# A change to a kernel

A Trainium2 kernel in raw Bass. Each change is traced through the code before it is run; then its result is given, and at the end why.

## The inputs

From the reference program:

~~~python
kernel_name = 'mk_gnn_ffn_d2_gnn_r32_cc86c4'
~~~

The reference program's inputs, by name, type and shape:

~~~text
x: float32 [256, 512]
src: int32 [4352]
dst: int32 [4352]
edge_attr_512: float32 [4352, 512]
L0_gnn_W: float32 [512, 512]
L0_gnn_b: float32 [512]
L0_gnn_diffusion_weights: float32 [4]
L0_ffn_Wr: float32 [512, 4]
L0_ffn_br: float32 [4]
L0_ffn_Wgate: float32 [4, 512, 4]
L0_ffn_bgate: float32 [4, 4]
L0_ffn_W1: float32 [16, 512, 64]
L0_ffn_W3: float32 [16, 512, 64]
L0_ffn_W2: float32 [16, 64, 512]
L1_gnn_path_coeffs: float32 [64]
L1_gnn_path_indices: int32 [64, 3]
L1_ffn_controller: float32 [512, 16, 4]
L1_ffn_f1: float32 [512, 16, 4, 32]
L1_ffn_f2: float32 [16, 4, 32, 512]
~~~

## The kernel

This version passes the check below. Parts that the changes do not touch are left out, as marked.

~~~python
import concourse.bass as bass
from concourse import mybir
from contextlib import ExitStack
def graph_and_experts(nc, x, src, dst, edge, gnn_w, gnn_b, diff_w, wr, br, wgate, bgate,
                      w1, w3, w2, coef, paths, ctrl, f1, f2, out):
    F32, BF16, I32 = mybir.dt.float32, mybir.dt.bfloat16, mybir.dt.int32
    ALU, ACT, AX = mybir.AluOpType, mybir.ActivationFunctionType, mybir.AxisListType
    P = 128
    N, D = x.shape
    H = N // P
    KC = D // P
    E = src.shape[0]
    T = E // P
    NP = coef.shape[0]
    U = 32
    NS = D // U
    G = wr.shape[1]
    EX = wgate.shape[1]
    HC = w2.shape[0] // P
    STEPS = diff_w.shape[0] - 1
    TG = 16
    NG = N // TG
    ES = ctrl.shape[1]
    FC = f2.shape[0] // P
    EQ = ES // FC
    FE = P // EQ
    PH = P // TG
    ROWQ = 4
    RQ = P // ROWQ
    EQX = EX // ROWQ
    QF = FC // EQ
    GR = 32 // TG
    NR = P // 32
    BLOCKS = [10, 14, 10]
    FIRST = [0, 10, 24]
    KEPT = [8, 6, 4]
    PT = 4
    PE_TILES = 8
    PT2 = [k - PT for k in KEPT]
    ROW_PATHS = -(-NP // 3)
    COL_PATHS = -(-NP // 6)
    assert NS ** 6 <= 2 ** 24
    LEAD, REST_LEAD = 6, 11
    NB = len(BLOCKS)
    QT = -(-PE_TILES // 4)
    BMAX = max(BLOCKS)
    LATE = FIRST[2]
    SLOTS = 12
    OWN_SLOTS, XN_SLOTS, PART_SLOTS = 5, 2, 3
    DR = 5
    BEHIND = 14
    DIRECT = [0, 8, 0]
    FREE_SLOTS = 2
    SPLIT = 8
    KEPT_AT = BLOCKS[2] - KEPT[2] - (BLOCKS[2] - SPLIT)
    SPLIT_ROWS = 2
    OH_A, OH_B = 7, 9
    STEP_W = N + 2
    assert sum(BLOCKS) == T and STEPS == 3
    with ExitStack() as ctx:
        def sb(name, shape, dt=F32):
            return ctx.enter_context(nc.sbuf_tensor(name, shape, dt))
        def sem(name):
            return ctx.enter_context(nc.semaphore(name))
        psum = ctx.enter_context(nc.psum_tensor("psum", [P, 8 * 512], F32))
        bank = [psum[:, i * 512:(i + 1) * 512] for i in range(8)]
        def product_sums(room, n, k):
            b = room.bitcast(mybir.dt.uint8).rearrange("p (s e) -> p s e", e=4 * n)
            return b[:, bass.ds(k, 1), :].rearrange("p o e -> p (o e)").bitcast(F32)
        def path_sums(k):
            return product_sums(psum[:, 4 * 512:], PT * U, k)
        def more_sums(b, k):
            return product_sums(psum[:, 0:NS * PT2[b] * U], PT2[b] * U, k)
# ... lines 74 to 96 left out
        xn_rows = nc.dram_tensor("xn_rows", [N, D], F32, kind="Internal").ap()
        big = sb("big", [P, (2 * BLOCKS[0] + BLOCKS[1] + BLOCKS[1] - KEPT[1]) * D + T * STEP_W // 2 + 2 * T + 3 * NP])
        prod = sb("prod", [P, OWN_SLOTS, BMAX, U])
        dst_oh = sb("dst_oh", [P, DR, N])
        xparts = sb("xparts", [P, 3, H, D], BF16)
        ident = sb("ident", [P, P])
        iota_w = sb("iota_w", [P, STEP_W], BF16)
        iota_b = iota_w[:, 0:N]
        node_id = sb("node_id", [P, H])
        zero_b = sb("zero_b", [P, P], BF16)
        tie = sb("tie", [P, P])
        take = carve(sb("row_room", [P, EQ + P // EQ + 2 * PH + GR + 2 * P])[:])
# ... lines 109 to 121 left out
        def extra_slots(room, n):
            return room[:, 0:n * BMAX * U].rearrange("p (s t u) -> p s t u", s=n, u=U)
# ... lines 124 to 129 left out
        def slot(n):
            return slots[n % SLOTS]
        def direct(b, p):
            return p < DIRECT[b]
# ... lines 134 to 140 left out
        x1g = [take([BLOCKS[0], D]), take([BLOCKS[1], D])]
        late_sums = take([BLOCKS[1] - KEPT[1], D])
        sum_room = [take([BLOCKS[0], D]), late_sums]
        step_room = take([T * STEP_W], BF16)
        steps = step_room.rearrange("p (t n) -> p t n", n=STEP_W)
        dst_ohb = step_room[:, 0:T * N].rearrange("p (t n) -> p t n", n=N)
        idx_i = take([2, T], I32)
        path_i = take([NP, 3], I32)[0:1]
        kept_sums = [sum_room[0][:, 0:KEPT[0], :], x1g[1][:, 0:KEPT[1], :], sum_room[0][:, 0:KEPT[2], :]]
        rest_sums = [sum_room[0][:, KEPT[0]:, :], sum_room[1], sum_room[0][:, KEPT[2]:, :]]
        take = carve(x1g[1].rearrange("p t f -> p (t f)"))
        sum_parts = take([SPLIT, 3, D], BF16)
# ... lines 153 to 201 left out
        def load_words(engine, lo, n):
            regs = [engine.alloc_register(f"{engine.engine.name}_word{load_words.made + i}") for i in range(n)]
            load_words.made += n
            engine.load(regs, path_w[0:1, lo:lo + n])
            return [engine.snap(r, donate=True, min_val=0, max_val=NS ** 6 - 1) for r in regs]
        load_words.made = 0
        def moved(engine, value, top):
            reg = engine.alloc_register(f"{engine.engine.name}_moved{load_words.made}")
            load_words.made += 1
            engine.reg_mov(reg, value)
            return engine.snap(reg, donate=True, min_val=0, max_val=top)
        def move_word(engine, words, i):
            words[i] = moved(engine, words[i], NS ** 6 - 1)
        def column(word, field):
            v = word
            if field:
                v = v // NS ** field
            if field < 5:
                v = v % NS
            return nc.s_assert_within(v, 0, NS - 1,
                                      skip_runtime_bounds_check_because="segment numbers are below the segments")
        def segment(ap, seg):
            b = ap.bitcast(mybir.dt.uint8).rearrange("p t (s u) -> p t s u", u=4 * U)
            return b[:, :, bass.ds(seg, 1), :].rearrange("p t o u -> p t (o u)").bitcast(mybir.dt.float32)
        def first_column(words, p):
            return column(words[p % ROW_PATHS], 2 * (p // ROW_PATHS))
        def out_column(words, p):
            return column(words[p % ROW_PATHS], 2 * (p // ROW_PATHS) + 1)
        def single_column(words, p):
            return column(words[p // 6], p % 6)
        def scatter_order(b):
            tiles = [FIRST[b] + i % BLOCKS[b] for i in range(KEPT[b], KEPT[b] + BLOCKS[b])]
            return [(FIRST[b] + i, t) for i, t in enumerate(tiles)]
        def tile_sums(b, t):
            i = t - FIRST[b]
            return kept_sums[b][:, i, :] if i < KEPT[b] else rest_sums[b][:, i - KEPT[b], :]
        def scatter_paths(b):
            n = BLOCKS[b - 1] if b else 0
            return [1 + i * (NP - 4) // n for i in range(n)]
        scatter_tile = {n: t for b in range(NB) for n, t in scatter_order(b)}
        split_tiles = [t for _, t in scatter_order(NB - 1)][BLOCKS[NB - 1] - SPLIT:]
        def gather_bank(t):
            return bank[(0, 1, 2, 4, 5, 6, 7, 3)[t % 8]]
        def sum_banks(b):
            return [4, 5, 6, 7] + list(range(PT2[b]))
        def banks_before(b):
            return sum(len(sum_banks(i)) for i in range(b))
        def rows_bank(q, h):
            return bank[(6, 7, 0, 1, 2, 3, 4, 5)[H * q + h]]
        def y_rows(i):
            k, r = divmod(i, NR)
            return yT[:, 2 * k:2 * k + 2].rearrange("p k c (h r n) -> p h (k c) r n", h=H, r=NR)[:, :, :, r, :]
        def f2_sb(c):
            return f2_lo[:, c, :] if c < 6 else f2_hi[:, c - 6, :]
        x_in, idx_in, w_in, w1_in, w3_in, w2_in = (sem(n) for n in
                                                   ("x_in", "idx_in", "w_in", "w1_in", "w3_in", "w2_in"))
        edge_in = [sem(f"edge_in{b}") for b in range(NB)]
        ctrl_in, f1_in, f2_in, f2b_in, small_in, stored = (sem(n) for n in ("ctrl_in", "f1_in", "f2_in", "f2b_in", "small_in", "stored"))
        bias_in, path_in, packed = sem("bias_in"), sem("path_in"), sem("packed")
        made = sem("made")
        const = sem("const")
        chain = sem("chain")
        var_ready, root_ready = sem("var_ready"), sem("root_ready")
        xn_ready, xn_act, centred = sem("xn_ready"), sem("xn_act"), sem("centred")
        xnT_ps, xnT_a, xnT_v = sem("xnT_ps"), sem("xnT_a"), sem("xnT_v")
        idx_ready, onehot = sem("idx_ready"), sem("onehot")
        steps_v, steps_a, dst_hot = sem("steps_v"), sem("steps_a"), sem("dst_hot")
        shift_v, shift_a = sem("shift_v"), sem("shift_a")
        h_ps, h_ready = sem("h_ps"), sem("h_ready")
        bc_ps, bc_copied, src_made = sem("bc_ps"), sem("bc_copied"), sem("src_made")
        cnt_ps, link_ready, sym_ps, adj_ready = (sem(n) for n in ("cnt_ps", "link_ready", "sym_ps", "adj_ready"))
        cmat_ready, s2_ps, s3_ps, series_ready, series2_ready = (
            sem(n) for n in ("cmat_ready", "s2_ps", "s3_ps", "series_ready", "series2_ready"))
        diff_ps, relu_done = sem("diff_ps"), sem("relu_done")
        logit_ps, route_in, exp_done, tw_ready, twT_ps, twT_ready = (
            sem(n) for n in ("logit_ps", "route_in", "exp_done", "tw_ready", "twT_ps", "twT_ready"))
        up_ps, gated, hid, tw_ps, hid_w, down_ps, x2_ready = (
            sem(n) for n in ("up_ps", "gated", "hid", "tw_ps", "hid_w", "down_ps", "x2_ready"))
        part_a, part_r = sem("part_a"), sem("part_r")
        gat_ps, gathered, gathered_odd = sem("gat_ps"), sem("gathered"), sem("gathered_odd")
        mults, sums, psums = sem("mults"), sem("sums"), sem("psums")
        cleared = [sem(f"cleared{b}") for b in range(NB)]
        block_ps, block_out = sem("block_ps"), sem("block_out")
        scattered, x3_ready = sem("scattered"), sem("x3_ready")
        half_done = sem("half_done")
        hi_done, left_done, mid_done, lo_done = (sem(n) for n in ("hi_done", "left_done", "mid_done", "lo_done"))
        lg_ps, perm_ready, pt_ps, bd_ready, y_ps, y_even = (
            sem(n) for n in ("lg_ps", "perm_ready", "pt_ps", "bd_ready", "y_ps", "y_even"))
        y_odd = sem("y_odd")
        pf_ps, back_ready, in_ps, bd_made, rows_ps, rows_h0, rows_h1, fin = (
            sem(n) for n in ("pf_ps", "back_ready", "in_ps", "bd_made", "rows_ps", "rows_h0", "rows_h1", "fin"))
        xn_out, scaled, dst_made = sem("xn_out"), sem("scaled"), sem("dst_made")
        row_in = [sem(f"row_in{b}") for b in range(NB)]
        rows_hi, rows_left, rows_mid, rows_lo = (sem(n) for n in ("rows_hi", "rows_left", "rows_mid", "rows_lo"))
        bd_ready_a, fin_lo = sem("bd_ready_a"), sem("fin_lo")
        sel_ready, row_masks, res_ps = sem("sel_ready"), sem("row_masks"), sem("res_ps")
        hid_made, hidT_ps = sem("hid_made"), sem("hidT_ps")
        block = ctx.enter_context(nc.Block())
        def by_vector(t):
            return t % 3 == 2
        def halves(ap):
            return ap.rearrange("(h p) f -> p h f", p=P)
        def rows(ap):
            return ap.rearrange("(c p) n -> p c n", p=P)
        edge_v = edge.rearrange("(p t) f -> p t f", p=P)
        @block.sync
        def _(sp):
            sp.dma_start(idx_i[:, 0], src.rearrange("(p t) -> p t", p=P)).then_inc(idx_in, 16)
            sp.dma_start(idx_i[:, 1], dst.rearrange("(p t) -> p t", p=P)).then_inc(idx_in, 16)
            sp.dma_start(xs[:], halves(x)).then_inc(x_in, 16)
            sp.dma_start(w_sb, rows(gnn_w)).then_inc(w_in, 16)
            sp.dma_start(bias_b, gnn_b.rearrange("(o n) -> o n", o=1).broadcast_to([P, D])).then_inc(bias_in, 16)
            sp.dma_start(dw_b, diff_w.rearrange("(o n) -> o n", o=1).broadcast_to([P, STEPS + 1])).then_inc(bias_in, 16)
            sp.dma_start(route_bias[:, 0:G], br.rearrange("(o n) -> o n", o=1).broadcast_to([P, G])).then_inc(small_in, 16)
            sp.dma_start(route_bias[:, G:], bgate.rearrange("(o n) -> o n", o=1).broadcast_to([P, EX])).then_inc(small_in, 16)
            sp.dma_start(w_cat[:, :, 0:G], rows(wr)).then_inc(small_in, 16)
            sp.dma_start(w_cat[:, :, G:], rows(wgate)).then_inc(small_in, 16)
            sp.dma_start(coef_b[:], coef.rearrange("(o n) -> o n", o=1).broadcast_to([P, NP])).then_inc(small_in, 16)
            sp.dma_start(path_i, paths.rearrange("(o n) k -> o n k", o=1)).then_inc(path_in, 16)
            sp.dma_start(w1_sb, rows(w1)).then_inc(w1_in, 16)
            sp.dma_start(w3_sb, rows(w3)).then_inc(w3_in, 16)
            sp.dma_start(w2_sb, rows(w2)).then_inc(w2_in, 16)
            for b in range(NB - 1):
                t = FIRST[b]
                sp.dma_start(edges[:, t:t + BLOCKS[b], :], edge_v[:, t:t + BLOCKS[b], :]).then_inc(edge_in[b], 16)
            for h in range(H):
                sp.wait_ge(xn_ready, H + h + 2)
                sp.dma_start(xn_rows[h * P:(h + 1) * P, :], xn[:, h, :]).then_inc(xn_out, 16)
            for i, t in enumerate(range(LATE, T, 2)):
                sp.wait_ge(mults, 20 + 8 * i)
                sp.dma_start(edges[:, t:t + 2, :], edge_v[:, t:t + 2, :]).then_inc(edge_in[NB - 1], 16)
            sp.wait_ge(mults, NP * (NB - 1))
            sp.dma_start(ctrl_sb, rows(ctrl)).then_inc(ctrl_in, 16)
            w = f1.shape[1] // 2
            for i in range(2 * KC):
                sp.wait_ge(mults, NP * (NB - 1) + 4 + 5 * i)
                sp.dma_start(f1_sb[:, i // 2, i % 2 * w:(i % 2 + 1) * w], rows(f1)[:, i // 2, i % 2 * w:(i % 2 + 1) * w])\
                    .then_inc(f1_in, 16)
            for i in range(0, 6, 2):
                sp.wait_ge(mults, NP * (NB - 1) + 44 + 3 * i)
                sp.dma_start(f2_lo[:, i:i + 2, :], rows(f2)[:, i:i + 2, :]).then_inc(f2_in, 16)
            sp.wait_ge(mults, NP * NB)
            sp.dma_start(f2_hi, rows(f2)[:, 6:FC, :]).then_inc(f2b_in, 16)
            for i, (h, lo, hi) in enumerate(((0, 0, D), (1, 0, D // 2), (1, D // 2, D))):
                sp.wait_ge(fin, i + 1)
                sp.dma_start(halves(out)[:, h, lo:hi], xs[:, h, lo:hi]).then_inc(stored, 16)
            sp.wait_ge(stored, 16 * 3)
        @block.gpsimd
        def _(pool):
            def eye_of(ap, base, made_at):
                pool.wait_ge(made, made_at)
                return nc.gpsimd.affine_select(out=ap, in_=ap, compare_op=ALU.not_equal, fill=1.0, base=base,
                                               pattern=[[-1, ap.shape[-1]]], channel_multiplier=1)
            nc.gpsimd.memset(ident[:], 0.0).then_inc(made, 1)
            nc.gpsimd.memset(ident_b, 0.0).then_inc(made, 1)
            nc.gpsimd.memset(eye, 0.0).then_inc(made, 1)
            nc.gpsimd.memset(zero_b[:], 0.0).then_inc(const, 1)
            nc.gpsimd.iota(iota_w[:], pattern=[[1, STEP_W]], base=0, channel_multiplier=0,
                           allow_small_or_imprecise_dtypes=True).then_inc(const, 1)
            nc.gpsimd.iota(node_id[:], pattern=[[P, H]], base=0, channel_multiplier=1,
                           allow_small_or_imprecise_dtypes=True).then_inc(const, 1)
            nc.gpsimd.memset(eps[:], 1e-5).then_inc(const, 1)
            eye_of(ident[:], 0, 1).then_inc(const, 1)
# ... lines 365 to 375 left out
            def gather_rows(b):
# ... lines 377 to 380 left out
                for i in range(0 if b else PE_TILES, BLOCKS[b]):
                    if b == 1 and i >= 4:
                        pool.wait_ge(mults, 4 * (i - 3))
                    if b == 2 and i >= 2:
                        pool.wait_ge(mults, NP + 3 * (i - 1))
                    nc.gpsimd.indirect_dma_start(
# ... lines 387 to 394 left out
            nc.gpsimd.iota(tie[:].rearrange("p (g t) -> p g t", t=TG), pattern=[[0, PH], [1, TG]], base=0,
                           channel_multiplier=0, allow_small_or_imprecise_dtypes=True).then_inc(sel_ready, 1)
            se_v = select.rearrange("k (c g e) -> k c g e", g=PH, e=EQ)
            for h in range(H):
# ... lines 399 to 406 left out
        def _(act):
            def root_of_variance(n, h):
                act.wait_ge(var_ready, H * n + h + 1)
                nc.scalar.activation(root[:, h:h + 1], mv[:, h, 1:2], ACT.Sqrt, bias=eps[:]).then_inc(root_ready, 1)
            def normalise_first(n, of):
                act.wait_ge(centred, n)
                nc.scalar.activation(xn[:, 0, :], of[:, 0, :], ACT.Identity, bias=shift[:], scale=rstd[:, 0:1]).then_inc(xn_act, 1)
            def copy_xnT(stage, to, h):
                act.wait_ge(xnT_ps, (0, 2, 5)[stage] + h + 1)
                chunks = KC if stage == 0 or h == 0 else KC // 2
                nc.scalar.activation(to[:, 0:chunks, h * P:(h + 1) * P],
                                     bank[h][:, 0:chunks * P].rearrange("p (c n) -> p c n", n=P), ACT.Copy).then_inc(xnT_a, 1)
            act.wait_ge(const, 4)
            def copy_broadcast(lo, hi):
                for q in range(lo, hi):
                    n = min(4, PE_TILES - 4 * q) * P
                    act.wait_ge(bc_ps, q + 1)
                    nc.scalar.activation(src_bc[:, q * 512:q * 512 + n], bank[6 + q % 2][:, 0:n], ACT.Copy)\
                        .then_inc(bc_copied, 1)
            nc.scalar.activation(root[:, H:H + 1], eps[:], ACT.Sqrt)
            scalar_tiles = [t for t in range(T) if not by_vector(t)]
            def make_steps(lo, hi):
                for t in scalar_tiles[lo:hi]:
                    nc.scalar.activation(steps[:, t, :], iota_w[:], ACT.Sign, bias=idx_f[:, 2, t:t + 1], scale=-1.0)\
                        .then_inc(steps_a, 1)
            act.wait_ge(idx_ready, 3)
            make_steps(0, 8)
            for h in range(H):
                root_of_variance(0, h)
            copy_broadcast(0, 2)
            make_steps(8, 12)
            for h in range(H):
                copy_xnT(0, xnT, h)
            make_steps(12, T)
            copy_broadcast(2, QT)
            act.wait_ge(cnt_ps, 1)
            nc.scalar.activation(shifted[:, 0, :], bank[4][:, 1:N + 1], ACT.Copy).then_inc(shift_a, 1)
            act.wait_ge(xnT_a, 2)
            for h in range(H):
                act.wait_ge(diff_ps, h + 1)
                nc.scalar.activation(xn[:, h, :], bank[6 + h], ACT.Relu, scale=rinv[:, h, :]).then_inc(relu_done, 1)
            root_of_variance(1, 0)
            normalise_first(1, xs)
            root_of_variance(1, 1)
            for h in range(H):
                copy_xnT(1, xnT, h)
            act.wait_ge(route_in, 1)
            nc.scalar.activation(small[:, 0:40], small[:, 0:40], ACT.Exp).then_inc(exp_done, 1)
            for c in range(HC):
                act.wait_ge(up_ps, c + 1)
                if c >= 2:
                    act.wait_ge(hid, c - 1)
                nc.scalar.activation(gate[c % 2], bank[2 + c % 4][:, 0:N], ACT.Silu).then_inc(gated, 1)
            act.wait_ge(packed, 3)
            words = load_words(act, ROW_PATHS, COL_PATHS)
            act.wait_ge(dst_hot, T)
            for n in range(DR):
                nc.scalar.activation(dst_oh[:, n, :], dst_ohb[:, scatter_tile[n], :], ACT.Copy).then_inc(dst_made, 1)
            nc.scalar.activation(root[:, H:H + 1], eps[:], ACT.Sqrt)
            for h in range(H):
                root_of_variance(2, h)
                act.wait_ge(xn_ready, H + h + 2)
                nc.scalar.activation(xparts[:, 0, h, :], xn[:, h, :], ACT.Copy).then_inc(part_a, 1)
                act.wait_ge(part_r, 2 * h + 1)
                nc.scalar.activation(xparts[:, 1, h, :], rest[:, h, :], ACT.Copy).then_inc(part_a, 1)
            def copy_gathered(t):
                act.wait_ge(gat_ps, t + 1)
                nc.scalar.activation(x1g[0][:, t, :], gather_bank(t), ACT.Copy).then_inc(gathered, 1)
            def one_hot(n):
                act.wait_ge(scattered, n - DR + 1)
                nc.scalar.activation(dst_oh[:, n % DR, :], dst_ohb[:, scatter_tile[n], :], ACT.Copy).then_inc(dst_made, 1)
            def scattered_at(n):
                b = max(i for i in range(NB) if FIRST[i] <= n)
                return NP * (b + 1) + scatter_paths(b + 1)[n - FIRST[b]]
            def scale(n):
                b, p = n // NP, n % NP
                if p == DIRECT[b]:
                    act.wait_ge(edge_in[b], 16 if b < NB - 1 else 16 * (BLOCKS[b] // 2))
                if b and (p % 6 == 0 or p == DIRECT[b]):
                    move_word(act, words, p // 6)
                if n == FREE_SLOTS:
                    act.wait_ge(xn_out, 16 * H)
                if n == FREE_SLOTS + XN_SLOTS:
                    act.wait_ge(part_r, 2 * H)
                if n == OWN_SLOTS + XN_SLOTS:
                    act.wait_ge(gat_ps, PE_TILES)
                if n >= SLOTS:
                    act.wait_ge(psums, n + 1 - SLOTS)
                    act.wait_ge(sums, n + 1 - SLOTS)
                nc.scalar.activation(slot(n)[:, 0:BLOCKS[b], :],
                                     segment(edges[:, FIRST[b]:FIRST[b] + BLOCKS[b], :], single_column(words, p)),
                                     ACT.Copy, scale=coef_b[:, p:p + 1]).then_inc(scaled, 1)
            def copy_sums(b, lo, hi):
                if b >= 2:
                    act.wait_ge(scattered, FIRST[b - 1])
                for i, q in enumerate(sum_banks(b)[lo:hi], lo):
                    act.wait_ge(block_ps, banks_before(b) + i + 1)
                    if i < PT:
                        nc.scalar.activation(
                            kept_sums[b][:, 0:PT, i * P:(i + 1) * P].rearrange("p t (k u) -> p k t u", u=U),
                            bank[q].rearrange("p (k t u) -> p k t u", t=PT, u=U), ACT.Copy).then_inc(block_out, 1)
                    else:
                        w = D // PT2[b]
                        nc.scalar.activation(
                            kept_sums[b][:, PT:KEPT[b], (i - PT) * w:(i - PT + 1) * w].rearrange("p t (k u) -> p k t u", u=U),
                            bank[q].rearrange("p (k t u) -> p k t u", t=PT2[b], u=U), ACT.Copy).then_inc(block_out, 1)
            act.wait_ge(small_in, 16 * 5)
            for n in range(FREE_SLOTS + XN_SLOTS):
                scale(n)
            for t in range(0, PE_TILES, 2):
                copy_gathered(t)
            for n in range(FREE_SLOTS + XN_SLOTS, NP * NB):
                b, p = n // NP, n % NP
                if b == 1 and p == 0:
                    copy_sums(0, 0, 8)
                if b == 2 and p == 0:
                    act.wait_ge(scattered, FIRST[1])
                    for i in range(BLOCKS[b] - KEPT[b]):
                        nc.scalar.activation(rest_sums[b][:, i, :], zero_b[:, 0:1].broadcast_to([P, D]), ACT.Copy)\
                            .then_inc(cleared[b], 1)
                for m in range(DR, T - SPLIT):
                    if scattered_at(m - DR) + BEHIND == n:
                        one_hot(m)
                if not direct(b, p):
                    scale(n)
                if b == 2 and p == LEAD - 1:
                    copy_sums(1, 0, PT)
                if b == 2 and p == REST_LEAD - 1:
                    copy_sums(1, PT, 8)
            for m in range(DR, T - SPLIT):
                if scattered_at(m - DR) + BEHIND >= NP * NB:
                    one_hot(m)
            act.wait_ge(sums, NP * NB)
            act.wait_ge(scattered, FIRST[2])
            kept_banks = len(sum_banks(NB - 1))
            for i in range(SPLIT + 1):
                if i == KEPT_AT:
                    act.wait_ge(block_out, banks_before(NB))
                if i < SPLIT:
                    nc.scalar.activation(sum_parts[:, i, 0, :], tile_sums(NB - 1, split_tiles[i]), ACT.Copy).then_inc(hi_done, 1)
                if i:
                    act.wait_ge(left_done, i)
                    nc.scalar.activation(sum_parts[:, i - 1, 1, :], tile_sums(NB - 1, split_tiles[i - 1]), ACT.Copy)\
                        .then_inc(mid_done, 1)
                    if i < KEPT_AT:
                        copy_sums(NB - 1, (i - 1) * kept_banks // (KEPT_AT - 1), i * kept_banks // (KEPT_AT - 1))
            def keep_x3(h):
                if h:
                    act.wait_ge(xn_ready, 2 * H + 2)
                nc.scalar.activation(xs[:, h, :], bank[2 + h], ACT.Copy).then_inc(x3_ready, 1)
            root_of_variance(3, 0)
            normalise_first(2, psum[:, 2 * 512:4 * 512].rearrange("p (h d) -> p h d", h=H))
            root_of_variance(3, 1)
            for h in range(H):
                copy_xnT(2, xnT2, h)
            for h in range(H):
                keep_x3(h)
            act.wait_ge(row_masks, 3)
            act.wait_ge(pt_ps, GR)
            nc.scalar.activation(perm_r[:, :, :, 1, :].rearrange("p h c e -> p (h c) e"),
                                 bank[6][:, 0:P].rearrange("p (c e) -> p c e", e=EQ), ACT.Copy, scale=pair_of[:, 1:2])\
                .then_inc(bd_ready_a, 1)
            for i in range(0, H * NR, 2):
                act.wait_ge(y_ps, i + 1)
                nc.scalar.activation(y_rows(i), bank[i].rearrange("p (h a n) -> p h a n", h=H, n=GR * EQ), ACT.Copy).then_inc(y_even, 1)
            def keep_hidden(k):
                act.wait_ge(hidT_ps, k + 1)
                nc.scalar.activation(hid_bd[:, 8 * k:8 * k + 8, :].rearrange("p c n -> p (c n)"), bank[4 + k], ACT.Copy)\
                    .then_inc(bd_made, 1)
            keep_hidden(0)
            def row_high(q, h):
                act.wait_ge(rows_ps, H * q + h + 1)
                nc.scalar.activation(row_parts[:, q, h, 0, :], rows_bank(q, h), ACT.Copy).then_inc(rows_hi, 1)
            def row_middle(q, h):
                act.wait_ge(rows_left, H * q + h + 1)
                nc.scalar.activation(row_parts[:, q, h, 1, :], row_left[:, q, h, :], ACT.Copy).then_inc(rows_mid, 1)
            def keep_rows(q):
                act.wait_ge(rows_ps, H * q + 1)
                nc.scalar.activation(made_rows[:, q - SPLIT_ROWS, 0, :], rows_bank(q, 0), ACT.Copy).then_inc(rows_h0, 1)
# ... lines 586 to 597 left out
        def _(dve):
            links = [0]
            lns = [0]
            def link(ins):
                links[0] += 1
                ins.then_inc(chain, 1)
                dve.wait_ge(chain, links[0])
            def variance(h, of=xs[:]):
                link(nc.vector.bn_stats(out=stats[:, h, :], in_=of[:, h, :]))
                nc.vector.bn_aggr(out=mv[:, h, :], in_=stats[:, h, :]).then_inc(var_ready, 1)
            def normalise(h, of=xs[:]):
                lns[0] += 1
                dve.wait_ge(root_ready, lns[0])
                link(nc.vector.reciprocal(rstd[:, h:h + 1], root[:, h:h + 1]))
                nc.vector.tensor_scalar(xn[:, h, :], of[:, h, :], mv[:, h, 0:1], rstd[:, h:h + 1],
                                        ALU.subtract, ALU.mult).then_inc(xn_ready, 1)
            def centre():
                lns[0] += 1
                dve.wait_ge(root_ready, lns[0])
                link(nc.vector.reciprocal(rstd[:, 0:1], root[:, 0:1]))
                nc.vector.scalar_tensor_tensor(out=shift[:], in0=mv[:, 0, 0:1], scalar=-1.0, in1=rstd[:, 0:1],
                                               op0=ALU.mult, op1=ALU.mult).then_inc(centred, 1)
            def copy_xnT(stage, to):
                dve.wait_ge(xnT_ps, (0, 2, 5)[stage] + 3)
                nc.vector.tensor_copy(to[:, KC // 2:, P:2 * P], bank[7][:, 0:KC // 2 * P].rearrange("p (c n) -> p c n", n=P))\
                    .then_inc(xnT_v, 1)
            def one_hots(lo, hi):
                for t in range(lo, hi):
                    nc.vector.tensor_scalar(src_oh[:, t, :], iota_b, idx_f[:, 0, t:t + 1], None, ALU.is_equal)\
                        .then_inc(onehot, 1)
                    if by_vector(t):
                        nc.vector.tensor_scalar(steps[:, t, :], iota_w[:], idx_f[:, 2, t:t + 1], None, ALU.is_le)\
                            .then_inc(steps_v, 1)
            def dst_one_hots(lo, hi):
                for t in range(lo, hi):
                    nc.vector.tensor_scalar(dst_ohb[:, t, :], iota_b, idx_f[:, 1, t:t + 1], None, ALU.is_equal)\
                        .then_inc(dst_hot, 1)
            dve.wait_ge(idx_in, 32)
# ... lines 636 to 654 left out
            def src_one_hots(lo, hi):
                for q in range(lo, hi):
                    n = min(4, PE_TILES - 4 * q) * P
                    dve.wait_ge(bc_copied, q + 1)
                    for h in range(H):
                        nc.vector.tensor_scalar(src_t[:, h, q * 512:q * 512 + n], src_bc[:, q * 512:q * 512 + n],
                                                node_id[:, h:h + 1], None, ALU.is_equal).then_inc(src_made, 1)
# ... lines 662 to 705 left out
            R = H * (1 + G)
            sm = [0]
            def room(n):
                v = small[:, sm[0]:sm[0] + n]
                sm[0] += n
                return v
# ... lines 712 to 724 left out
            def pairs():
                return room(R * G * G).rearrange("p (r i j) -> p r i j", i=G, j=G)
# ... lines 727 to 763 left out
                def part(lo, n):
                    return path_w[:, lo:lo + n].rearrange("o (n k) -> o n k", k=1)
# ... lines 766 to 783 left out
            def hidden(c):
                dve.wait_ge(gated, c + 1)
                nc.vector.tensor_tensor(hT[:, c, :], gate[c % 2], bank[2 + c % 4][:, N:2 * N], ALU.mult).then_inc(hid, 1)
# ... lines 787 to 801 left out
            def fold(to, of, k):
                return nc.vector.tensor_reduce(to.rearrange("p (e o) -> p e o", o=1), of.rearrange("p (a e) -> p e a", e=k), AX.X,
                                               ALU.add)
            def count_runs(to, of, k):
                return nc.vector.tensor_reduce(to.rearrange("p (e o) -> p e o", o=1), of.rearrange("p (e a) -> p e a", e=k), AX.X,
                                               ALU.add)
# ... lines 808 to 837 left out
            def multiply(n):
                b, p = divmod(n, NP)
                if b and p < ROW_PATHS:
                    words[b][p] = moved(dve, words[b - 1][p], NS ** 6 - 1)
                if b and p % 6 == 0 and direct(b, p):
                    words[b][ROW_PATHS + p // 6] = moved(dve, words[b - 1][ROW_PATHS + p // 6], NS ** 6 - 1)
                tiles, xg = BLOCKS[b], x1g[b % 2]
# ... lines 845 to 853 left out
                if direct(b, p):
                    if n >= SLOTS:
                        dve.wait_ge(psums, n + 1 - SLOTS)
                    i2 = single_column(words[b][ROW_PATHS:], p)
                    nc.vector.scalar_tensor_tensor(
# ... lines 859 to 863 left out
            def add(n):
                b, p = divmod(n, NP)
                if p == 0:
                    dve.wait_ge(mults, n + 1)
                    dve.wait_ge(cleared[b], (1, 2, BLOCKS[b] - KEPT[b])[b])
                if n:
                    dve.wait_ge(sums, n)
                v = segment(rest_sums[b], out_column(words[b], p))
                nc.vector.tensor_tensor(v, v, slot(n)[:, KEPT[b]:BLOCKS[b], :], ALU.add).then_inc(sums, 1)
            multiply(0)
            for n in range(NP * NB):
# ... lines 875 to 925 left out
            def row_rest(q, h):
                dve.wait_ge(rows_hi, H * q + h + 1)
                nc.vector.tensor_tensor(row_left[:, q, h, :], rows_bank(q, h), row_parts[:, q, h, 0, :], ALU.subtract)\
                    .then_inc(rows_left, 1)
            def row_low(q, h):
                dve.wait_ge(rows_mid, H * q + h + 1)
                nc.vector.tensor_tensor(row_parts[:, q, h, 2, :], row_left[:, q, h, :], row_parts[:, q, h, 1, :], ALU.subtract)\
                    .then_inc(rows_lo, 1)
            def keep_rows(q):
                dve.wait_ge(rows_ps, H * q + 2)
                nc.vector.tensor_copy(made_rows[:, q - SPLIT_ROWS, 1, :], rows_bank(q, 1)).then_inc(rows_h1, 1)
# ... lines 937 to 951 left out
        def _(pe):
            mm = nc.tensor.matmul
            def keep_warm(to, n):
                for _ in range(n):
                    mm(to[:, 0:N], zero_b[:], iota_b, start=True, stop=True)
            def transpose_xn(stage):
                for h in range(H):
                    if stage:
                        keep_warm(bank[5], ((22, 4), (8, 5))[stage - 1][h])
                    if stage and h == 0:
                        pe.wait_ge(xn_act, stage)
                    else:
                        pe.wait_ge(xn_ready, (h + 1, H + 1, 2 * H + 2)[stage])
                    for kc in range(KC):
                        apart = stage and h and kc >= KC // 2
                        to = bank[7][:, (kc - KC // 2) * P:(kc - KC // 2 + 1) * P] if apart else bank[h][:, kc * P:(kc + 1) * P]
                        last = nc.tensor.transpose(to, xn[:, h, kc * P:(kc + 1) * P], ident[:])
                        if kc == KC - 1 or stage and h and kc == KC // 2 - 1:
                            last.then_inc(xnT_ps, 1)
            def wait_xnT(stage, h, kc):
                if kc == 0:
                    pe.wait_ge(xnT_a, H * stage + h + 1)
                if stage and h and kc == KC // 2:
                    pe.wait_ge(xnT_v, stage)
            pe.wait_ge(const, 2)
# ... lines 977 to 979 left out
            def broadcast(q):
                if q >= 2:
                    pe.wait_ge(bc_copied, q - 1)
                for t in range(4 * q, min(4 * q + 4, PE_TILES)):
                    last = mm(bank[6 + q % 2][:, (t % 4) * P:(t % 4 + 1) * P], src_b[:, t:t + 1].broadcast_to([P, P]),
                              ident_b, start=True, stop=True)
                last.then_inc(bc_ps, 1)
            def count(lo, hi):
                for t in range(lo, hi):
                    pe.wait_ge(onehot, t + 1)
                    if by_vector(t):
                        pe.wait_ge(steps_v, sum(by_vector(i) for i in range(t + 1)))
                    else:
                        pe.wait_ge(steps_a, sum(not by_vector(i) for i in range(t + 1)))
                    for h in range(H):
                        last = mm(bank[4 + h][:, 0:STEP_W], src_oh[:, t, h * P:(h + 1) * P], steps[:, t, :],
                                  start=t == 0, stop=t == T - 1)
                if hi == T:
                    last.then_inc(cnt_ps, 1)
# ... lines 999 to 1004 left out
            def project(h, lo, hi):
                for kc in range(lo, hi):
                    last = mm(bank[2 + h], xnT[:, kc, h * P:(h + 1) * P], w_sb[:, kc, :], start=kc == 0, stop=kc == KC - 1)
                if hi == KC:
                    last.then_inc(h_ps, 1)
            def square(to, left, right, done, ready):
                for h in range(H):
                    for c in range(H):
                        pe.wait_ge(ready, c + 1)
                        last = mm(to[:, h * N:(h + 1) * N], left[:, c, h * P:(h + 1) * P], right[:, c, :],
                                  start=c == 0, stop=c == H - 1)
                last.then_inc(done, 1)
# ... lines 1017 to 1023 left out
            for h in range(H):
                for c in range(H):
                    o = bank[0][:, h * N + c * P:h * N + (c + 1) * P]
                    mm(o, ident_b, link_b[:, h, c * P:(c + 1) * P], start=True, stop=False)
                    last = mm(o, link_b[:, c, h * P:(h + 1) * P], ident_b, start=False, stop=True)
            last.then_inc(sym_ps, 1)
            project(0, 3, KC)
# ... lines 1031 to 1053 left out
            for c in range(HC):
# ... lines 1055 to 1065 left out
                    last.then_inc(twT_ps, 1)
                if c == 5:
                    pe.wait_ge(twT_ready, ROWQ)
                    pe.wait_ge(sel_ready, 1)
                    for i in range(HC // ROWQ):
                        for j in range(ROWQ):
                            last = mm(bank[(0, 1, 6, 7)[j]][:, i * N:(i + 1) * N],
                                      spread[j * RQ:j * RQ + EX, 2 * i:2 * i + 2, :].rearrange("k e n -> k (e n)"),
                                      twT[j * RQ:j * RQ + EX, :], start=True, stop=True)
                            if i == HC // ROWQ - 1:
                                last.then_inc(tw_ps, 1)
            pe.wait_ge(w2_in, 16)
            for h in range(H):
                for c in range(HC):
                    if h == 0 and c % 2 == 0:
                        pe.wait_ge(hid_w, c // 2 + 1)
                    last = mm(bank[2 + h], hT[:, c, h * P:(h + 1) * P], w2_sb[:, c, :], start=c == 0, stop=c == HC - 1)
                last.then_inc(down_ps, 1)
            def gather_part(t, h, k):
                last = mm(gather_bank(t), src_t[:, h, t * P:(t + 1) * P], xparts[:, k, h, :],
                          start=h == 0 and k == 0, stop=h == H - 1 and k == 2)
                if h == H - 1 and k == 2:
                    last.then_inc(gat_ps, 1)
            def scatter(b, n, t):
                if n == FIRST[b]:
                    pe.wait_ge(sums, NP * (b + 1))
                if t == FIRST[b] or n == 0:
                    pe.wait_ge(block_out, banks_before(b + 1))
                if n == 0:
                    for h in range(H):
                        mm(bank[2 + h], ident[:], xs[:, h, :], start=True, stop=False)
                pe.wait_ge(dst_made, n + 1)
                for h in range(H):
                    last = mm(bank[2 + h], dst_oh[:, n % DR, h * P:(h + 1) * P], tile_sums(b, t), start=False, stop=False)
                last.then_inc(scattered, 1)
            def scatter_split(i, h):
                pe.wait_ge(lo_done, i + 1)
                for k in range(3):
                    last = mm(bank[2 + h], dst_ohb[:, split_tiles[i], h * P:(h + 1) * P], sum_parts[:, i, k, :],
                              start=False, stop=i == SPLIT - 1 and k == 2)
                if i == SPLIT - 1:
                    last.then_inc(half_done, 1)
            pe.wait_ge(src_made, 2 * QT)
            pe.wait_ge(part_a, 2)
            pe.wait_ge(part_r, 2)
            pe.wait_ge(x2_ready, 1)
            for t in range(8):
                if t == 7:
                    pe.wait_ge(x2_ready, H)
                for k in range(3):
                    gather_part(t, 0, k)
            pe.wait_ge(part_a, 3)
            for t in range(8):
                gather_part(t, 1, 0)
            pe.wait_ge(part_a, 4)
            pe.wait_ge(part_r, 4)
            for t in range(8):
                gather_part(t, 1, 1)
                gather_part(t, 1, 2)
            pe.wait_ge(packed, 3)
            words = load_words(pe, ROW_PATHS + COL_PATHS, COL_PATHS)
            for b in range(NB):
                scatters = scatter_order(b - 1) if b else []
                scatter_at = scatter_paths(b)
                if b == 0:
                    pe.wait_ge(gathered, PE_TILES // 2)
                    pe.wait_ge(gathered_odd, PE_TILES // 2)
                for i, q in enumerate(sum_banks(b)):
                    if b:
                        pe.wait_ge(block_out, banks_before(b - 1) + i + 1)
                    mm(bank[q], zero_b[:], dst_ohb[:, 0:2, :].rearrange("p t n -> p (t n)"), start=True, stop=False)
                    for _ in range(2 if b else 0):
                        mm(bank[4][:, 0:N], zero_b[:], iota_b, start=False, stop=False, skip_group_check=True)
                for p in range(NP):
                    if b and p % 6 == 0:
                        move_word(pe, words, p // 6)
                    to = single_column(words, p)
                    pe.wait_ge(mults, NP * b + p + 1)
                    product = slot(NP * b + p)
                    last = mm(path_sums(to), ident[:], product[:, 0:PT].rearrange("p t u -> p (t u)"),
                              start=False, stop=False, skip_group_check=True)
                    if KEPT[b] > PT:
                        last = mm(more_sums(b, to), ident[:], product[:, PT:KEPT[b]].rearrange("p t u -> p (t u)"),
                                  start=False, stop=False, skip_group_check=True)
                    last.then_inc(psums, 1)
                    if KEPT[b] > PT and b and p % 2:
                        mm(bank[4][:, 0:N], zero_b[:], iota_b, start=False, stop=False, skip_group_check=True)
                    if p in scatter_at:
                        scatter(b - 1, *scatters[scatter_at.index(p)])
                for q in sum_banks(b):
                    mm(bank[q], zero_b[:], dst_ohb[:, 0:2, :].rearrange("p t n -> p (t n)"), start=False, stop=True).then_inc(block_ps, 1)
            pe.wait_ge(sums, NP * NB)
            for n, t in scatter_order(NB - 1)[:BLOCKS[NB - 1] - SPLIT]:
                scatter(NB - 1, n, t)
            for i in range(SPLIT - 2):
                for h in range(H):
                    scatter_split(i, h)
            for h in range(H):
                for i in range(SPLIT - 2, SPLIT):
                    scatter_split(i, h)
            transpose_xn(2)
            pe.wait_ge(ctrl_in, 16)
            keep_warm(bank[5], 3)
            wait_xnT(2, 0, 0)
            for kc in range(KC):
                for h in range(H):
                    if h:
                        wait_xnT(2, h, kc)
                    last = mm(bank[4][h * ES:(h + 1) * ES, 0:P], ctrl_sb[:, kc, :], xnT2[:, kc, h * P:(h + 1) * P],
                              start=kc == 0, stop=kc == KC - 1)
            last.then_inc(lg_ps, 1)
            keep_warm(bank[7], 11)
            pe.wait_ge(perm_ready, 1)
            for k in range(GR):
                nc.tensor.transpose(bank[5 + k][:, 0:P], permT, ident[:]).then_inc(pt_ps, 1)
            keep_warm(bank[7], 5)
            pe.wait_ge(bd_ready, 1)
            pe.wait_ge(bd_ready_a, 1)
            pe.wait_ge(x3_ready, H)
            for kc in range(KC):
                for h in range(H):
                    for r in range(NR):
                        at = (H * h + kc % 2) * P
                        last = mm(bank[NR * (kc // 2) + r][:, at:at + P], xn[32 * r:32 * r + 32, h, kc * P:(kc + 1) * P],
                                  perm_r[32 * r:32 * r + 32, h].rearrange("p c g e -> p (c g e)"), start=True, stop=True)
                        if kc % 2 and h == H - 1:
                            last.then_inc(y_ps, 1)
            pe.wait_ge(y_even, 1)
            pe.wait_ge(y_odd, 1)
            pe.wait_ge(perm_ready, 2)
            for q in range(QF):
                for h in range(H):
                    last = mm(bank[h][:, q * P:(q + 1) * P], select[h * ES:(h + 1) * ES, q * P:(q + 1) * P],
                              permT_b[h * ES:(h + 1) * ES, :], start=True, stop=True)
                    if q == QF - 1:
                        last.then_inc(pf_ps, 1)
            pe.wait_ge(y_even, NR // 2)
            mm(bank[2], zero_b[:], select, start=True, stop=False)
            pe.wait_ge(y_odd, NR // 2)
            pe.wait_ge(f1_in, 16 * 2 * KC)
            def transpose_hidden(k):
                pe.wait_ge(hid_made, k + 1)
                for i in range(EQ):
                    last = nc.tensor.transpose(bank[4 + k][:, i * P:(i + 1) * P], hid_x[:, k, i, :], ident[:])
                last.then_inc(hidT_ps, 1)
            def hidden_in(k, i, lo, hi):
                for kc in range(lo, hi):
                    for j in range(2):
                        c = 8 * k + 2 * i + j
                        last = mm(bank[2 + k][64 * j:64 * j + 64, i * P:(i + 1) * P], yT[:, kc, c, :],
                                  f1_sb[:, kc, c * P:(c + 1) * P], start=k > 0 and kc == 0, stop=k > 0 and kc == KC - 1, skip_group_check=True)
                return last
            for i in range(EQ):
                hidden_in(0, i, 0, KC // 2)
            pe.wait_ge(y_even, H * NR // 2)
            pe.wait_ge(y_odd, H * NR // 2)
            for i in range(EQ):
                hidden_in(0, i, KC // 2, KC)
            mm(bank[2], zero_b[:], select, start=False, stop=True).then_inc(in_ps, 1)
            for i in range(EQ):
                if i == EQ // 2:
# ... lines 1227 to 1232 left out
            for q in range(QF):
# ... lines 1234 to 1236 left out
                for h in range(H):
                    for j in range(EQ):
                        c = EQ * q + j
                        last = mm(rows_bank(q, h)[j * FE:(j + 1) * FE, :], hid_bd[:, c, h * FE:(h + 1) * FE], f2_sb(c),
                                  start=True, stop=True)
                    last.then_inc(rows_ps, 1)
            for h, lo, hi in ((0, 0, D), (1, 0, D // 2), (1, D // 2, D)):
                to = bank[6 + h if lo == 0 else 0][:, 0:hi - lo]
                for q in range(SPLIT_ROWS):
                    pe.wait_ge(rows_lo, H * q + h + 1)
                    for k in range(3):
                        mm(to, back_b[:, h, q, :], row_parts[:, q, h, k, lo:hi], start=q == 0 and k == 0, stop=False)
                for q in range(QF - SPLIT_ROWS):
                    pe.wait_ge((rows_h0, rows_h1)[h], q + 1)
                    last = mm(to, back[:, h, q, :], made_rows[:, q, h, lo:hi], start=False, stop=q == QF - SPLIT_ROWS - 1)
                last.then_inc(res_ps, 1)
def kernel(**inputs):
# ... lines 1254 to 1257 left out
    E, D, HID = a["L0_ffn_W1"].shape
# ... lines 1259 to 1267 left out
    arrays = {k: np.ascontiguousarray(v) for k, v in arrays.items()}
    nc = bacc.Bacc("TRN2", target_bir_lowering=False, num_devices=1)
    args = [nc.dram_tensor(f"in_{k}", v.shape, mybir.dt.from_np(v.dtype), kind="ExternalInput").ap()
            for k, v in arrays.items()]
    out = nc.dram_tensor("out", a["x"].shape, mybir.dt.float32, kind="ExternalOutput").ap()
# ... lines 1273 to 1276 left out
~~~

## The check

Each version is built for the chip and then run in the instruction-level simulator with its race detector on. The run must end, and the outputs must be finite and agree with the reference within bounds. A version can fail by a data race, a semaphore race, a deadlock, NaN or inf, wrong values, a read of memory that it has not written, or a refusal by the build. The simulator fills memory that was never written with NaN and refuses most reads of bytes that still belong to an earlier tile.

## Change 1, to the kernel above

~~~diff
--- before.py
+++ after.py
@@ -281,7 +281,7 @@
         gat_ps, gathered, gathered_odd = sem("gat_ps"), sem("gathered"), sem("gathered_odd")
         mults, sums, psums = sem("mults"), sem("sums"), sem("psums")
         cleared = [sem(f"cleared{b}") for b in range(NB)]
-        block_ps, block_out = sem("block_ps"), sem("block_out")
+        block_out = sem("block_out")
         scattered, x3_ready = sem("scattered"), sem("x3_ready")
         half_done = sem("half_done")
         hi_done, left_done, mid_done, lo_done = (sem(n) for n in ("hi_done", "left_done", "mid_done", "lo_done"))
@@ -500,7 +500,7 @@
                 if b >= 2:
                     act.wait_ge(scattered, FIRST[b - 1])
                 for i, q in enumerate(sum_banks(b)[lo:hi], lo):
-                    act.wait_ge(block_ps, banks_before(b) + i + 1)
+                    act.wait_ge(psums, NP * (b + 1))
                     if i < PT:
                         nc.scalar.activation(
                             kept_sums[b][:, 0:PT, i * P:(i + 1) * P].rearrange("p t (k u) -> p k t u", u=U),
@@ -1133,9 +1133,9 @@
                 for i, q in enumerate(sum_banks(b)):
                     if b:
                         pe.wait_ge(block_out, banks_before(b - 1) + i + 1)
-                    mm(bank[q], zero_b[:], dst_ohb[:, 0:2, :].rearrange("p t n -> p (t n)"), start=True, stop=False)
+                    mm(bank[q], zero_b[:], dst_ohb[:, 0:2, :].rearrange("p t n -> p (t n)"), start=True, stop=True)
                     for _ in range(2 if b else 0):
-                        mm(bank[4][:, 0:N], zero_b[:], iota_b, start=False, stop=False, skip_group_check=True)
+                        mm(bank[4][:, 0:N], zero_b[:], iota_b, start=False, stop=True, skip_group_check=True)
                 for p in range(NP):
                     if b and p % 6 == 0:
                         move_word(pe, words, p // 6)
@@ -1143,17 +1143,15 @@
                     pe.wait_ge(mults, NP * b + p + 1)
                     product = slot(NP * b + p)
                     last = mm(path_sums(to), ident[:], product[:, 0:PT].rearrange("p t u -> p (t u)"),
-                              start=False, stop=False, skip_group_check=True)
+                              start=False, stop=True, skip_group_check=True)
                     if KEPT[b] > PT:
                         last = mm(more_sums(b, to), ident[:], product[:, PT:KEPT[b]].rearrange("p t u -> p (t u)"),
-                                  start=False, stop=False, skip_group_check=True)
+                                  start=False, stop=True, skip_group_check=True)
                     last.then_inc(psums, 1)
-                    if KEPT[b] > PT and b and p % 2:
-                        mm(bank[4][:, 0:N], zero_b[:], iota_b, start=False, stop=False, skip_group_check=True)
+                    if KEPT[b] > PT and b and p % 2 and p < NP - 1:
+                        mm(bank[4][:, 0:N], zero_b[:], iota_b, start=False, stop=True, skip_group_check=True)
                     if p in scatter_at:
                         scatter(b - 1, *scatters[scatter_at.index(p)])
-                for q in sum_banks(b):
-                    mm(bank[q], zero_b[:], dst_ohb[:, 0:2, :].rearrange("p t n -> p (t n)"), start=False, stop=True).then_inc(block_ps, 1)
             pe.wait_ge(sums, NP * NB)
             for n, t in scatter_order(NB - 1)[:BLOCKS[NB - 1] - SPLIT]:
                 scatter(NB - 1, n, t)
~~~

### Trace

1. The diff, hunk by hunk.
- Semaphore declarations: `block_ps` is removed and `block_out` stays.
- ACT `copy_sums`: the wait `block_ps >= banks_before(b) + i + 1` becomes `psums >= NP * (b + 1)`. It guards reads of the banks in `sum_banks(b)`.
- PE, start of each block: the zero matmul on each bank gets `stop=True`, as do the two warming matmuls on bank 4.
- PE path loop: product matmuls into banks 4-7 (`path_sums`) and from bank 0 (`more_sums`) get `stop=True`. The warming matmul gets `stop=True` and the condition `p < NP - 1`.
- PE, end of each block: the closing zero matmuls, with their `block_ps` increments, are removed.

2. Constants. `KEPT = [8, 6, 4]` and `PT = 4` give `PT2 = [4, 2, 0]`. So `sum_banks(0) = [4,5,6,7,0,1,2,3]`, `sum_banks(1) = [4,5,6,7,0,1]`, `sum_banks(2) = [4,5,6,7]`. `banks_before` is 0, 8, 14, 18 for 0 to 3.

3. Does `psums >= NP*(b+1)` cover every write into the banks of block b? PE executes `last.then_inc(psums, 1)` once per path, NP times per block, and nothing else printed increments it. So the value NP*(b+1) is reached only by path NP-1 of block b. When `KEPT[b] > PT`, `last` is the `more_sums` matmul, and the `path_sums` matmul before it carries no increment. The Trainium skill's TensorE page states that matmuls start and complete in program order and that one increment on the last is sound. All earlier zero, warming and product matmuls are thus finished, whichever bank the register-held `to` selected.

4. What does PE issue after that increment, before ACT has read? In block 0, path NP-1: the warming matmul needs `b` nonzero, so none. For b = 1, `KEPT[1] = 6 > 4`, so a warming matmul into bank 4 runs after odd paths. If NP is even, path NP-1 is odd and that matmul would land in bank 4 after the final increment, beside ACT's read of bank 4. The added `p < NP - 1` excludes it. If NP is odd, the last warming matmul is after p = NP-2, ahead of the final increment. In block 2, `KEPT[2] = PT`, so none.

5. Can a scatter follow the final increment? `scatter_paths(b)` yields `1 + i*(NP-4)//n` with i at most n-1, below NP-3, so path NP-1 has none. Scatters write only banks 2 and 3 in any case. Banks 2 and 3 matter as sum banks in block 0 alone, where `scatters` is empty. The first scatter, n = 0, waits `block_out >= banks_before(1) = 8`, after ACT has copied banks 2 and 3.

6. Next block's zero matmuls. For b = 1, bank index i waits `block_out >= i + 1`; i = 0 is bank 4, the first bank copied in block 0, and i = 5 is bank 1, the sixth copied. For b = 2, i = 0..3 waits 9..12, the copies of banks 4..7 of block 1. The two warming matmuls hit bank 4 alone, already released at i = 0. While ACT reads bank 5, PE may write bank 4, a different bank. The Trainium skill's PSUM page restricts two engines only on the same bank and quadrant. No collision results.

7. After block 2. PE waits `sums >= 3*NP`, then runs two scatters into banks 2 and 3: `scatter_order(2)` starts with tiles 28 and 29, so neither `t == FIRST[b]` nor n = 0 holds. `transpose_xn(2)` then warms bank 5. Is ACT finished with banks 4-7 by then? `KEPT_AT = 10 - 4 - 2 = 4`; for i = 1, 2, 3 ACT calls `copy_sums(2, ...)` on ranges 0:1, 1:2, 2:4, and at i = 4 waits `block_out >= 18`. The split scatters of tiles 24..27 need `lo_done`, whose chain begins with `hi_done` incremented after that wait. PE reaches bank 5 only after all eight splits. The DVE link from `left_done` to `lo_done` is in lines left out, and untouched.

8. Accumulation. Zero matmul with `start=True` clears the bank's bits on all quadrants and writes all 512 columns (`dst_ohb[:, 0:2, :]` is 2*N wide; N = 256), setting every bit. The later `start=False` products add. Does the earlier `stop=True` end the accumulation? The PSUM page says `last_mm` behaves as 0x0, with no observable effect. The removed closing matmul only added `zero_b` times a one-hot, that is zero. Values are unchanged.

9. Does the group check object? Each zero matmul now opens and closes its own group, and every following `start=False` matmul on those banks carries `skip_group_check=True`, already present before the change. No unmarked `start=False` matmul targets these banks in the loop; the removed closing ones were the only such. Groups in banks 2 and 3 for the scatter are opened by `ident` with `start=True, stop=False` at n = 0, after the block 0 use closed. When ACT reads banks 4-7, no open group is left by the flags. How the checker treats a skipped `stop=True` is not stated by the Trainium skill, but nothing printed makes it refuse.

10. Waits that vanished with the removed block. `block_ps` also implied, for ACT, that the scatters interleaved in block b were complete and that `mults >= NP*(b+1)`. The final path increments `psums` after `pe.wait_ge(mults, NP*b + NP)` and after every scatter of that block (step 5), so both still hold. Thus `kept_sums[1]`, which overlays `x1g[1]`, is written after block 1's products. `kept_sums[2]` also keeps its `scattered >= 10` wait.

11. Deadlock. `copy_sums(0)` is called at n = NP, and needs `psums = NP`. Those paths need products 0..NP-1, whose ACT scales are already issued. `copy_sums(1)` at block 2, p = LEAD-1 needs `psums = 2*NP`, likewise a value of a previous block. PE's path to that value never waits for block 1's copies. The old wait demanded a later PE event, so the new one is met no later.

12. Semaphore semantics. `psums` has one incrementer, PE, in order; ACT and DVE wait with thresholds and nothing clears it. Does any unprinted line still name `block_ps`? All 18 `block_out` increments are accounted for by ACT's `copy_sums` (8, 6, 4), so no other consumer is implied. The unseen DVE lines cannot be checked.

13. Weighing. No fault was found. The riskiest access is ACT's read of bank 4 at the end of block 1 beside PE's warming matmul, closed by `p < NP - 1` together with the `block_out` wait ahead of the next block's zero matmul. The remaining doubt is the group bookkeeping. The forecast is that the version passes.

Verdict before the run: it passes the check (chance of passing: 88 in 100).

### Result

The version passed the check.

## Why change 1 passed

A near version failed with a data race:

~~~text
PsumBankConflict: PSUM bank conflict (core 0): Activation READ(psum) and the earlier PE WRITE(psum) both use PSUM bank 4, partitions 0-31, and nothing orders them: the earlier instruction is PE instruction #634 and engine Activation is only synchronized with PE instructions through #633.
Prior Instruction I-8848 :  PE Matmult out=[dt.float32@psum_set+2048:[[4096, 128], [1, 256]]] in=[dt.bfloat16@iota_w_set:[[258, 128], [1, 256]], dt.bfloat16@zero_b_set:[[128, 128], [1, 128]]] start_tensor_calc=False stop_tensor_calc=True tile_size=(128, 128) tile_position=(0, 0) 
[cut]
~~~

From that version to this one:

~~~diff
--- before.py
+++ after.py
@@ -1149,5 +1149,5 @@
                                   start=False, stop=True, skip_group_check=True)
                     last.then_inc(psums, 1)
-                    if KEPT[b] > PT and b and p % 2:
+                    if KEPT[b] > PT and b and p % 2 and p < NP - 1:
                         mm(bank[4][:, 0:N], zero_b[:], iota_b, start=False, stop=True, skip_group_check=True)
                     if p in scatter_at:
~~~

The version holds because ACT's new wait, `act.wait_ge(psums, NP * (b + 1))`, is met by the final path's last matmul, and PE then issues nothing into these banks until ACT has released them. The Trainium skill states that matmuls complete in program order, so that one increment covers all earlier writes.

The easiest place to break it was the warming matmul into bank 4, which follows `last.then_inc(psums, 1)` and increments nothing. After path NP-1 of block 1, no PE increment that ACT waits for before it reads bank 4 would cover it. `p < NP - 1` drops exactly that one.

The near version lacked only this condition. Its message names the pair: a PE write of bank 4, 256 columns from `iota_w` and `zero_b`, as PE instruction #634, against an Activation PSUM read synchronized only through #633. That fits the warming matmul just behind the final increment, so NP is even.

The deciding rule is in the PSUM page: two engines must not touch one bank and quadrant at once. The message enforces it as an ordering requirement. The next block's zero matmuls are held by `pe.wait_ge(block_out, banks_before(b - 1) + i + 1)`. A chip run is not run.

The trace in hindsight. Step 4 decided it, with step 3's single increment and step 6's `block_out` waits.

Step 9 is false where it says "No unmarked `start=False` matmul targets these banks in the loop": `scatter`, called in that loop, writes `bank[2 + h]` with `start=False, stop=False` and no skip flag, and banks 2 and 3 are sum banks of block 0. Those scatters run in blocks 1 and 2, so the verdict stands.

Step 9's doubt about the group check and step 12's about an unprinted use of `block_ps` are settled for the build and simulator by the pass. The near message settles step 4's open parity: NP is even. Step 7 relied on left-out DVE lines for `lo_done`.

To carry over. When a closing matmul's semaphore is replaced by an increment on the last useful matmul, check every later PE write to those banks, dummy warming matmuls included, until the reader's release is awaited.
